# A change to a kernel

A Trainium2 kernel in raw Bass. Each change is traced through the code before it is run; then its result is given, and at the end why.

## The inputs

From the reference program:

~~~python
kernel_name = 'mk_perceiver_d2_seqx_r8_a295b5'
~~~

The reference program's inputs, by name, type and shape:

~~~text
x: float32 [16, 64, 512]
ctx_4096: float32 [16, 1601, 512]
L0_xattn_Wq: float32 [512, 512]
L0_xattn_Wk: float32 [512, 128]
L0_xattn_Wv: float32 [512, 128]
L0_xattn_Wo: float32 [512, 512]
L0_attn_A_log: float32 [512, 16]
L0_attn_D: float32 [512]
L0_attn_x_proj_w: float32 [48, 512]
L0_attn_dt_proj_w: float32 [512, 16]
L0_attn_dt_proj_b: float32 [512]
L0_ffn_w_gate: float32 [256, 512]
L0_ffn_s_wgate: float32 [256]
L0_ffn_w_up: float32 [256, 512]
L0_ffn_s_wup: float32 [256]
L0_ffn_w_down: float32 [512, 256]
L0_ffn_s_wdown: float32 [512]
L0_ffn_inv_gate: float32 [512]
L0_ffn_inv_up: float32 [512]
L0_ffn_inv_inter: float32 [256]
L1_xattn_Wq: float32 [1536, 512]
L1_xattn_Wk: float32 [384, 512]
L1_xattn_Wv: float32 [384, 512]
L1_xattn_Wo: float32 [512, 1536]
L1_attn_W_in: float32 [2048, 512]
L1_attn_conv_w: float32 [1024, 4]
L1_attn_conv_b: float32 [1024]
L1_attn_Wx: float32 [64, 1024]
L1_attn_dt_ln_w: float32 [32]
L1_attn_b_ln_w: float32 [16]
L1_attn_c_ln_w: float32 [16]
L1_attn_Wdt: float32 [1024, 32]
L1_attn_dt_bias: float32 [1024]
L1_attn_A: float32 [1024, 16]
L1_attn_D_param: float32 [1024]
L1_attn_W_out: float32 [512, 1024]
L1_ffn_W_base: float32 [512, 512]
L1_ffn_b_base: float32 [512]
L1_ffn_W_gate: float32 [8, 512]
L1_ffn_W_thr: float32 [512]
L1_ffn_b_thr: float32 [1]
L1_ffn_A_w: float32 [8, 16, 512]
L1_ffn_B_w: float32 [8, 512, 16]
~~~

## The kernel

This version passes the check below. Parts that the changes do not touch are left out, as marked.

~~~python
from contextlib import ExitStack
import concourse.bass as bass
from concourse import mybir
F32 = mybir.dt.float32
BF16 = mybir.dt.bfloat16
F32R = mybir.dt.float32r
ALU = mybir.AluOpType
ACT = mybir.ActivationFunctionType
AX_X = mybir.AxisListType.X
P = 128
B, S, D = 16, 64, 512
CTX = 1601
NPAIR = B // 2
# ... lines 14 to 21 left out
    def sb(self, name, shape, dt=F32):
        return self.ctx.enter_context(self.nc.sbuf_tensor(f"{self.tag}_{name}", shape, dt))
    def ps(self, name, shape, dt=F32):
        return self.ctx.enter_context(self.nc.psum_tensor(f"{self.tag}_{name}", shape, dt))
    def sem(self, name):
        s = self.ctx.enter_context(self.nc.semaphore(f"{self.tag}_{name}"))
        self.sems.append(s)
        return s
# ... lines 30 to 39 left out
        self.eng, self.sem, self.n = eng, sem, 0
# ... lines 41 to 48 left out
TOK = B * S
# ... lines 50 to 59 left out
        dch, ve_ready, rstd_ready = r.sem("dve_chain"), r.sem("ve_ready"), r.sem("rstd_ready")
# ... lines 61 to 102 left out
        self.nc, self.consts, self.X, self.XnT, self.bank = nc, consts, X, XnT, bank
# ... lines 104 to 152 left out
N_STATE = 16
# ... lines 154 to 158 left out
        self.C = r.sb("Cn", [P, NR, HALF])
# ... lines 160 to 167 left out
        n, half = first + q % N_STATE, q // N_STATE % 2
        return self.scratch[n:n + 1, bass.ts(half, HALF)].broadcast_to([P, HALF])
B_ON_PE = (0, 2)
def c_on_pool(half, n, c):
    return c in (1, 3) or c == 2 and n % 2 == 1
def scan_states(nc, consts, tag, delta, du, duT, b_col, A, rows, q0, CN, skip, skip_col, out, gate=None):
    with ExitStack() as stack:
# ... lines 175 to 225 left out
        with nc.Block() as block:
# ... lines 227 to 237 left out
            def _(act):
                def times_b(m, i):
# ... lines 240 to 242 left out
                    nc.scalar.activation(scaled[:, m % 3, i, :], duT[:, t, :], ACT.Copy,
                                         scale=b_col(t, m % N_STATE)).then_inc(scaled_ready, 1)
# ... lines 245 to 349 left out
            def _(pe):
# ... lines 351 to 361 left out
                def add(s):
# ... lines 363 to 371 left out
                    nc.tensor.matmul(acc[:, c, :], consts["ident"][:, :], product, start=(n == 0),
                                     stop=(n == N_STATE - 1)).then_inc(summed, 1)
# ... lines 374 to 380 left out
def project_out(nc, consts, tag, X, XnT, o_scratch, rec_scratch, Wo, heads, hd):
    G = 4
    QT = 256
    with ExitStack() as stack:
# ... lines 385 to 387 left out
        on = r.sb("on", [P, G, TOK])
        rec = r.sb("rec", [heads, G, TOK])
        sel = r.sb("sel", [heads, heads, hd])
        ps = r.ps("ps", [P, 4, 512])
# ... lines 392 to 398 left out
        with nc.Block() as block:
            @block.sync
            def _(sp):
                sp.dma_start(rec[:, :, :], rec_scratch).then_inc(rec_in, 16)
                for n in range(TOK // QT):
                    for half in range(2):
                        src = o_scratch[half].rearrange("(h r) g t -> h r g t", r=32)[:, 0:hd, :, bass.ts(n, QT)]
                        for h in range(heads // 2):
                            row = half_rows * half + hd * h
# ... lines 408 to 412 left out
                nc.gpsimd.tensor_copy(sel[:, :, :], consts["ident"][0:heads, 0:heads].unsqueeze(2)
                                      .broadcast_to([heads, heads, hd])).then_inc(sel_made, 1)
# ... lines 415 to 421 left out
            def _(dve):
                def add(t):
# ... lines 424 to 472 left out
def l0_attention(nc, consts, X, x_rows, ctx_in, Wq, Wk, Wv, k_scratch, q_scratch, o_scratch, den_scratch):
# ... lines 474 to 477 left out
    MROW = 2 * HD
# ... lines 479 to 506 left out
    with ExitStack() as stack:
# ... lines 508 to 515 left out
        VT = r.sb("VT", [P, 2, CH[0][1]])
        V = [r.sb("V0", [P, KT, H, HD + 1])]
# ... lines 518 to 523 left out
        pch, dch = r.sem("pool_chain"), r.sem("dve_chain")
        e_full, e_free = r.sem("e_full"), r.sem("e_free")
        x_full, x_free = r.sem("x_full"), r.sem("x_free")
# ... lines 527 to 556 left out
        def step_body(first):
# ... lines 558 to 627 left out
            def read_maxima(dve, link, b, g, between=None):
# ... lines 629 to 642 left out
                for o in range(2):
                    row = 64 * o + MROW
# ... lines 645 to 704 left out
            def first_batch():
                with nc.Block() as block:
# ... lines 707 to 770 left out
                    def _(dve):
                        link = Chain(dve, dch)
                        def split_weights(n, hi, lo):
                            raw = VT[:, n, :].rearrange("p (c n) -> p c n", c=DC)
# ... lines 775 to 837 left out
            def all_batches():
                N = STEPS * B
                with nc.Block() as block:
# ... lines 841 to 887 left out
                    def _(act):
# ... lines 889 to 894 left out
                        for n in range(N):
# ... lines 896 to 905 left out
                            nc.scalar.activation(probs[0:KW[k], n % NPR, :, :].rearrange("p h q -> p (h q)"),
                                                 psE[0:KW[k], :], ACT.Exp, scale=HD ** -0.5).then_inc(e_free, 1)
# ... lines 908 to 974 left out
        with ExitStack() as inner:
            q = Region(nc, inner, "A0")
            XnT = q.sb("XnT", [P, DC, TOK])
# ... lines 978 to 983 left out
            raw = [VT[:, n, :].rearrange("p (c n) -> p c n", c=DC) for n in range(2)]
            k0, w = CH[0]
            nc.sync.dma_start(raw[0], Wk.rearrange("(c p) n -> p c n", p=P)).then_inc(wk_loaded, 16)
# ... lines 987 to 992 left out
            nc.sync.dma_start(raw[1], Wv.rearrange("(c p) n -> p c n", p=P)).then_inc(wv_loaded, 16)
# ... lines 994 to 1004 left out
            norm = TileNorm(nc, q, consts, X, XnT, lambda t: psX[:, t % 4 // 2, t % 2, :])
# ... lines 1006 to 1013 left out
        psE = r.ps("psE", [P, HG * HQ])
        psX = r.ps("psX", [P, 2, 2, 512])
        psY = r.ps("psY", [P, 512])
# ... lines 1017 to 1028 stand in the diff
    with ExitStack() as stack:
        r = Region(nc, stack, "B")
        XnT = r.sb("XnT", [P, DC, TOK])
        wx = r.sb("wx", [P, DC, RN])
        wdt = r.sb("wdt", [R, D])
        A = r.sb("A", [P, CN, N_STATE])
        Dd = r.sb("Dd", [P, CN])
        bias = r.sb("bias", [P, CN])
        xpT = r.sb("xpT", [RN, TOK])
        delta = r.sb("delta", [P, CN, TOK])
        du = r.sb("du", [P, CN, TOK])
# ... lines 1040 to 1047 stand in the diff
                         (bias[:, :], dtb)):
            nc.sync.dma_start(dst, src).then_inc(loaded, 16)
        project(XnT)
        ffn_weights.load()
        rows = Rows(r, bc_scratch, 2 * N_STATE)
# ... lines 1053 to 1058 stand in the diff
                    sp.wait_ge(x_out, 2)
                    sp.dma_start(bc_scratch[:, :], xpT[R:RN, :]).then_inc(out_done, 16)
                    sp.wait_ge(out_done, 16)
                    for k in range(NR):
# ... lines 1063 to 1065 left out
                def _(pe):
                    pe.wait_ge(loaded, 80)
                    for half in range(2):
                        for c in range(DC):
# ... lines 1070 to 1090 stand in the diff
                def _(dve):
# ... lines 1092 to 1129 stand in the diff
        acc = r.ps("acc", [P, CN, TOK])
        with nc.Block() as block:
            @block.vector
            def _(dve):
                for t in range(NPAIR):
                    dve.wait_ge(t_full, t + 1)
                    nc.vector.tensor_tensor(X[:, t, :], acc[:, t // 2, bass.ts(t % 2, 512)], X[:, t, :],
                                            ALU.add)
            @block.tensor
            def _(pe):
                for t in range(NPAIR):
                    for c in range(CN):
                        last = nc.tensor.transpose(acc[:, t // 2, 512 * (t % 2) + P * c:512 * (t % 2) + P * c + P],
                                                   yT[:, c, bass.ts(t, P)], consts["ident"][:, :])
# ... lines 1144 to 1147 left out
class FfnWeights:
    I = 256
    IC = I // P
    def __init__(self, nc, stack, Wgu, Wd, vec):
        I, IC = self.I, self.IC
# ... lines 1153 to 1158 left out
        self.loaded, self.split, self.chain = r.sem("loaded"), r.sem("split"), r.sem("pool_chain")
# ... lines 1160 to 1164 left out
    def load(self):
        nc = self.nc
        Wgu, Wd, vec = self.sources
        for dst, src in ((self.gu[:, :, :, :], Wgu), (self.d[:, :, :], Wd),
                         (self.vec[:, :], vec.broadcast_to([P, 3 * D + 3 * self.I]))):
            nc.sync.dma_start(dst, src).then_inc(self.loaded, 16)
    def prepare(self, pool):
        nc = self.nc
        link = Chain(pool, self.chain)
        pool.wait_ge(self.loaded, 48)
        for raw, s, hi, lo, n in ((self.gu[:, 0], self.sgu[0], self.gu_hi[:, 0], self.gu_lo[:, 0], DC),
                                  (self.gu[:, 1], self.sgu[1], self.gu_hi[:, 1], self.gu_lo[:, 1], DC),
                                  (self.d[:, :, :], self.sd, self.d_hi[:, :, :], self.d_lo[:, :, :], self.IC)):
            link(nc.gpsimd.tensor_tensor(raw, raw, s.unsqueeze(1).broadcast_to([P, n, s.shape[-1]]), ALU.mult))
            link(nc.gpsimd.tensor_copy(hi, raw))
            nc.gpsimd.tensor_tensor(lo, raw, hi.bitcast(F32), ALU.subtract).then_inc(self.split, 1)
def l0_ffn(nc, consts, X, W):
    I, IC = W.I, W.IC
    LIMIT = 10.0
    T = NPAIR
    with ExitStack() as stack:
# ... lines 1186 to 1200 left out
        dch = r.sem("dve_chain")
# ... lines 1202 to 1209 left out
        with nc.Block() as block:
            @block.vector
            def _(dve):
                link = Chain(dve, dch)
                def statistics(t):
                    link(nc.vector.bn_stats(stats[:, t, :], X[:, t, :]))
                    link(nc.vector.bn_aggr(mv[:, t, :], stats[:, t, :]))
                    nc.vector.tensor_scalar(ve[:, t:t + 1], mv[:, t, 1:2], EPS, None, ALU.add).then_inc(ve_ready, 1)
                def normalise(t):
# ... lines 1219 to 1222 left out
                    nc.vector.tensor_scalar(xb[:, t % 2, :], X[:, t, :], mv[:, t, 0:1], rstd[:, t:t + 1],
                                            ALU.subtract, ALU.mult).then_inc(xb_ready, 1)
                    dve.wait_ge(xb_ready, t + 1)
                    if t == 0:
                        dve.wait_ge(W.loaded, 48)
# ... lines 1228 to 1242 left out
                def gated(t):
# ... lines 1244 to 1249 left out
                    nc.vector.scalar_tensor_tensor(gu[:, b, :], psG[:, b, I:2 * I], sc[:, t, 1:2], gu[:, b, :],
                                                   ALU.mult, ALU.mult).then_inc(gu_read, 1)
# ... lines 1252 to 1263 left out
                def add(t):
# ... lines 1265 to 1299 left out
            def _(act):
                def to_integers(t):
                    act.wait_ge(rs_ready, t + 1)
                    for g in range(2):
                        nc.scalar.activation(xs[:, t % 3, g, :], xs[:, t % 3, g, :], ACT.Copy, bias=ROUND,
                                             scale=rs[:, t, g:g + 1]).then_inc(rounded, 1)
# ... lines 1306 to 1318 left out
                def inner_to_integers(t):
                    act.wait_ge(rsi_ready, t + 1)
                    nc.scalar.activation(xi[:, t % 2, :], xi[:, t % 2, :], ACT.Copy, bias=ROUND,
                                         scale=rsi[:, t:t + 1]).then_inc(i_rounded, 1)
# ... lines 1323 to 1392 left out
def l1_attention(nc, consts, X, ctx_in, Wq, Wk, Wv, Wo, q_scratch, o_scratch, x_scratch, xn_scratch):
# ... lines 1394 to 1409 left out
    ident, identr = consts["ident"], consts["identr"]
# ... lines 1411 to 1432 left out
    with ExitStack() as stack:
# ... lines 1434 to 1454 left out
        V = r.sb("V", [P, NK, H, HD])
# ... lines 1456 to 1463 left out
        pch, dch, made = r.sem("pool_chain"), r.sem("dve_chain"), r.sem("made")
# ... lines 1465 to 1470 left out
        e_full, e_free, x_full, x_free = r.sem("e_full"), r.sem("e_free"), r.sem("x_full"), r.sem("x_free")
# ... lines 1472 to 1503 left out
        def split_queries(pool, link, j):
# ... lines 1505 to 1508 left out
            raw = Qraw.rearrange("p m t -> p (m t)")
# ... lines 1510 to 1602 left out
        with ExitStack() as inner:
# ... lines 1604 to 1606 left out
            x_out, q_full = q.sem("x_out"), q.sem("q_full")
            q_out = [q.sem(f"q_out{n}") for n in range(QS)]
            staged = [q.sem(f"staged{p}") for p in range(2)]
            XnT = V[:, :, :, :].rearrange("p k h d -> p (k h d)")[:, 0:DC * TOK].rearrange("p (c t) -> p c t", c=DC)
# ... lines 1611 to 2011 left out
def l1_mamba(nc, consts, X, a, bc_scratch):
    DI, R, KC = 1024, 32, 4
    C = DI // P
    RN = R + 2 * N_STATE
    RMS_EPS = 1e-6
    PADDED = S + KC - 1
    CG = 4
    with ExitStack() as stack:
# ... lines 2020 to 2029 stand in the diff
        with ExitStack() as inner:
            q = Region(nc, inner, "E1")
            NW = 2
            Xhi, Xlo = q.sb("Xhi", [P, DC, TOK], F32R), q.sb("Xlo", [P, DC, TOK], F32R)
# ... lines 2034 to 2045 stand in the diff
            wx_in, share_made, pch = q.sem("wx_in"), q.sem("share_made"), q.sem("pool_chain")
            eps_made = q.sem("eps_made")
            loaded, full, padded, dch = q.sem("loaded"), q.sem("full"), q.sem("padded"), q.sem("dve_chain")
            emptied = {"u": q.sem("emptied_u"), "g": q.sem("emptied_g")}
            convd, sig_u, sig_g, silu_u = q.sem("convolved"), q.sem("sig_u"), q.sem("sig_g"), q.sem("silu_u")
            w_in = [q.sem(f"w_in{c}") for c in range(C)]
            hi_made, lo_made, x_lo = q.sem("hi_made"), q.sem("lo_made"), q.sem("x_lo")
# ... lines 2053 to 2069 stand in the diff
                    def product(c, kind, half):
                        n = 2 * c + kind
                        if n >= 3 and half == 0:
# ... lines 2073 to 2076 left out
                                                        x[:, k, bass.ts(half, 512)],
                                                        start=(w is whi and x is Xhi and k == 0),
                                                        stop=(w is wlo and k == DC - 1))
# ... lines 2080 to 2088 stand in the diff
                    for half in range(2):
                        for t in range(4 * half, 4 * half + 4):
                            if t >= 4:
                                pe.wait_ge(x_lo, t - 3)
# ... lines 2093 to 2096 left out
                            product(0, kind, half)
                    for c in range(1, C):
                        pe.wait_ge(lo_made, c + 1)
# ... lines 2100 to 2114 stand in the diff
                    def drain(c):
                        act.wait_ge(full, 2 * c + 1)
                        if c >= 2:
                            act.wait_ge(convd, c - 1)
                        nc.scalar.activation(up[:, c % 2, :, KC - 1:PADDED],
                                             ps[:, 2 * c % 3, :].rearrange("p (b t) -> p b t", b=B), ACT.Copy
# ... lines 2121 to 2125 left out
                    def sigmoid_u(c):
                        act.wait_ge(convd, c + 1)
                        if c >= 2:
                            act.wait_ge(silu_u, c - 1)
                        nc.scalar.activation(eu[:, c % 2, :], U[:, c, :], ACT.Sigmoid).then_inc(sig_u, 1)
                    def high(c):
# ... lines 2132 to 2134 left out
                        nc.scalar.activation(whi[:, c % NW, :, :, :], raw[:, :, :, c, :], ACT.Copy).then_inc(hi_made, 1)
                    high(0)
                    for t in range(NPAIR // 2):
                        norm.out(act, t)
# ... lines 2139 to 2144 stand in the diff
                            high(c + 1)
                        drain(c)
                        if c:
                            sigmoid_u(c - 1)
                        sigmoid_gate(c)
                    sigmoid_u(C - 1)
                    act.wait_ge(lo_made, C)
                    for half in range(2):
                        act.wait_ge(x_full, half + 1)
# ... lines 2154 to 2163 stand in the diff
                        pool.wait_ge(hi_made, c + 1)
                        nc.gpsimd.tensor_tensor(wlo[:, c % NW, :, :, :], raw[:, :, :, c, :],
# ... lines 2166 to 2178 stand in the diff
                                                 compare_op=ALU.is_ge, fill=0.0, base=N_STATE - 1,
                                                 pattern=[[0, N_STATE]], channel_multiplier=-1))
                    nc.gpsimd.affine_select(out=share[R:RN, R + N_STATE:RN], in_=share[R:RN, R + N_STATE:RN],
# ... lines 2182 to 2188 stand in the diff
                        nc.gpsimd.tensor_tensor(U[:, c, :], U[:, c, :], eu[:, c % 2, :], ALU.mult).then_inc(silu_u, 1)
                @block.vector
                def _(dve):
                    def low(t):
                        dve.wait_ge(norm.t_out, t + 1)
                        nc.vector.tensor_tensor(Xlo[:, :, bass.ts(t, P)],
                                                norm.bank(t).rearrange("p (c n) -> p c n", c=DC),
                                                Xhi[:, :, bass.ts(t, P)].bitcast(F32), ALU.subtract).then_inc(x_lo, 1)
                    for half in range(2):
# ... lines 2198 to 2200 left out
                        norm.normalise(dve, first + 1)
                        for t in (first, first + 1):
                            norm.normalise(dve, t + 2)
# ... lines 2204 to 2210 stand in the diff
                        z = U[:, c, :].rearrange("p (b t) -> p b t", b=B)
                        link(nc.vector.tensor_scalar(z, up[:, c % 2, :, 0:S], cols[:, c, 0:1],
                                                     cols[:, c, cb:cb + 1], ALU.mult, ALU.add))
                        for k in range(1, KC - 1):
                            link(nc.vector.scalar_tensor_tensor(z, up[:, c % 2, :, k:k + S], cols[:, c, k:k + 1], z,
                                                                ALU.mult, ALU.add))
                        nc.vector.scalar_tensor_tensor(z, up[:, c % 2, :, KC - 1:KC - 1 + S],
                                                       cols[:, c, KC - 1:KC], z, ALU.mult, ALU.add).then_inc(convd, 1)
# ... lines 2219 to 2227 stand in the diff
        rows = Rows(r, bc_scratch, 2 * N_STATE * (C // CG))
        wout = r.sb("wout", [P, C, D])
        w_loaded = r.sem("w_loaded")
        nc.sync.dma_start(wout[:, :, :], a["L1_attn_W_out"]).then_inc(w_loaded, 16)
        for g in range(C // CG):
            with ExitStack() as inner:
# ... lines 2234 to 2239 stand in the diff
                z_made, delta_made, du_made, t_full, t_out = (q.sem("z_made"), q.sem("delta_made"), q.sem("du_made"),
                                                              q.sem("t_full"), q.sem("t_out"))
                ORDER = B_ON_PE + tuple(c for c in range(CG) if c not in B_ON_PE)
                with ExitStack() as first:
                    acc = first.enter_context(nc.psum_tensor(f"E3{g}_z", [P, CG, TOK], F32))
                    with nc.Block() as block:
# ... lines 2246 to 2253 left out
                        def _(pe):
                            for k, c in enumerate(ORDER):
                                if g == 0 and k == CG - 1:
# ... lines 2257 to 2269 stand in the diff
                                for t in range(NPAIR):
                                    last = nc.tensor.transpose(acc[:, c, bass.ts(t, P)], du[:, c, bass.ts(t, P)],
                                                               consts["ident"][:, :])
                                last.then_inc(duT_full, 1)
                        @block.scalar
                        def _(act):
                            for k, c in enumerate(ORDER):
                                act.wait_ge(z_full, k + 1)
                                nc.scalar.activation(du[:, c, :], acc[:, c, :], ACT.Abs,
                                                     bias=cols[:, CG * g + c, dtb:dtb + 1]).then_inc(abs_made, 1)
                            for k, c in enumerate(ORDER):
                                act.wait_ge(abs_made, k + 1)
                                nc.scalar.activation(du[:, c, :], du[:, c, :], ACT.Exp, scale=-1.0).then_inc(exp_made, 1)
                            for k, c in enumerate(ORDER):
                                act.wait_ge(exp_made, k + 1)
                                nc.scalar.activation(du[:, c, :], du[:, c, :], ACT.Ln, bias=1.0).then_inc(ln_made, 1)
                            for k, c in enumerate(B_ON_PE):
                                act.wait_ge(duT_full, k + 1)
                                nc.scalar.activation(duT[:, :, bass.ts(k, P)],
                                                     acc[:, c, :].rearrange("p (t n) -> p t n", n=P), ACT.Copy
                                                     ).then_inc(duT_out, 1)
                        @block.gpsimd
                        def _(pool):
                            for k, c in enumerate(ORDER):
                                if c not in B_ON_PE:
                                    pool.wait_ge(delta_made, k + 1)
                                    nc.gpsimd.tensor_tensor(du[:, c, :], delta[:, c, :], U[:, CG * g + c, :], ALU.mult)
                        @block.vector
                        def _(dve):
                            for k, c in enumerate(ORDER):
                                dve.wait_ge(abs_made, k + 1)
                                nc.vector.tensor_scalar(delta[:, c, :], acc[:, c, :],
                                                        cols[:, CG * g + c, dtb:dtb + 1], 0.0,
                                                        ALU.add, ALU.max).then_inc(z_made, 1)
                                if g == 0 and k == 0:
                                    dve.wait_ge(t_full, 1)
                                    nc.vector.tensor_copy(pr[:, :, :], acc[:, ORDER[-1], 0:NPAIR * RN].rearrange(
                                        "p (t n) -> p t n", n=RN)).then_inc(t_out, 1)
                            for k, c in enumerate(ORDER):
                                dve.wait_ge(z_made, k + 1)
                                dve.wait_ge(ln_made, k + 1)
                                nc.vector.tensor_tensor(delta[:, c, :], delta[:, c, :], du[:, c, :], ALU.add
                                                        ).then_inc(delta_made, 1)
                                if c in B_ON_PE:
                                    dve.wait_ge(delta_made, k + 1)
                                    nc.vector.tensor_tensor(du[:, c, :], delta[:, c, :], U[:, CG * g + c, :],
                                                            ALU.mult).then_inc(du_made, 1)
                    q.restart()
                chunk = slice(CG * g, CG * g + CG)
                scan_states(nc, consts, f"ES{g}", delta, du, duT, lambda t, n: pr[:, t, R + n:R + n + 1], A[:, chunk, :], rows, 2 * N_STATE * g, CG, U[:, chunk, :],
                            lambda c: cols[:, CG * g + c, Dcol:Dcol + 1], U[:, chunk, :], Gt[:, chunk, :])
        def project(XnT):
            with ExitStack() as inner:
# ... lines 2323 to 2326 left out
                with nc.Block() as block:
                    @block.vector
                    def _(dve):
                        for t in range(NPAIR):
                            dve.wait_ge(full, t + 1)
                            nc.vector.tensor_tensor(X[:, t, :], acc[:, t, :], X[:, t, :], ALU.add).then_inc(added, 1)
# ... lines 2333 to 2362 left out
def l1_ffn(nc, consts, X, a, project):
    E, R = 8, 16
    SCALING, MAX_THRESHOLD = 2.0, 0.125
    SM = E * R + E + 1
    with ExitStack() as stack:
        r = Region(nc, stack, "F")
        XnT = r.sb("XnT", [P, DC, TOK])
        wb = r.sb("wb", [P, DC, D])
        ws = r.sb("ws", [P, DC, SM])
# ... lines 2372 to 2374 left out
        loaded = r.sem("loaded")
# ... lines 2376 to 2378 left out
        for dst, src in pairs:
            nc.sync.dma_start(dst, src).then_inc(loaded, 16)
# ... lines 2381 to 2388 left out
        ps = r.ps("ps", [P, 8, 512])
        dch, s_full, lg_ready, ex_ready = r.sem("dve_chain"), r.sem("s_full"), r.sem("lg_ready"), r.sem("ex_ready")
# ... lines 2391 to 2495 left out
def program(nc, a, out):
    with ExitStack() as stack:
        r = Region(nc, stack, "all")
        X = r.sb("X", [P, NPAIR, D])
        ident = r.sb("ident", [P, P])
        identr = r.sb("identr", [P, P], F32R)
        minus_half = r.sb("minus_half", [P, 1])
        consts = {"ident": ident, "identr": identr, "minus_half": minus_half[:, :]}
# ... lines 2504 to 2506 left out
        with nc.Block() as block:
            @block.gpsimd
            def _(pool):
# ... lines 2510 to 2512 left out
                link(nc.gpsimd.affine_select(out=ident[:, :], in_=ident[:, :], compare_op=ALU.not_equal, fill=1.0,
                                             base=0, pattern=[[-1, P]], channel_multiplier=1))
# ... lines 2515 to 2577 left out
~~~

## The check

Each version is built for the chip and then run in the instruction-level simulator with its race detector on. The run must end, and the outputs must be finite and agree with the reference within bounds. A version can fail by a data race, a semaphore race, a deadlock, NaN or inf, wrong values, a read of memory that it has not written, or a refusal by the build. The simulator fills memory that was never written with NaN and refuses most reads of bytes that still belong to an earlier tile. The race detector takes semaphore waits and drains, with what follows from them, as order. Queue order serves between TensorE's matmuls and transposes, except in the row-tile case below; on another engine it does not order a compute instruction's write after an earlier compute instruction's read, whatever the distance. It also counts as data races, when nothing orders them, two engines on one PSUM bank and 32-partition quadrant, reads included; two matmuls from different row tiles of one tiling mode into one bank and quadrant; and two Pool instructions in which different Q7 cores both read or both write the same 16 partitions, the cores being counted from each operand's start partition. A wait on an engine's compute instruction covers its earlier compute instructions. Most reads of SBUF or PSUM bytes last written under another tensor's name are refused, padding included.

## Change 1, to the kernel above

~~~diff
--- before.py
+++ after.py
@@ -1017,12 +1017,6 @@
         psO = r.ps("psO", [P, 512])
         sums_cleared = r.sem("sums_cleared")
         step_body(False)
-def softplus(nc, act, a_sem, base, z, spare):
-    nc.scalar.activation(spare, z, ACT.Abs).then_inc(a_sem, 1)
-    act.wait_ge(a_sem, base + 1)
-    nc.scalar.activation(spare, spare, ACT.Exp, scale=-1.0).then_inc(a_sem, 1)
-    act.wait_ge(a_sem, base + 2)
-    nc.scalar.activation(spare, spare, ACT.Ln, bias=1.0).then_inc(a_sem, 1)
 def l0_mamba(nc, consts, X, A_log, Dw, xproj, dtw, dtb, bc_scratch, ffn_weights, project):
     R, CN = 16, D // P
     RN = R + 2 * N_STATE
@@ -1040,8 +1034,10 @@
         duT = r.sb("duT", [P, NPAIR, len(B_ON_PE) * P])
         Bt = r.sb("Bt", [P, NPAIR, RN])
         loaded, out_done = r.sem("loaded"), r.sem("out_done")
-        x_full, x_out, z_full, z_ready = r.sem("x_full"), r.sem("x_out"), r.sem("z_full"), r.sem("z_ready")
-        lnd, dch, ach = r.sem("lnd"), r.sem("dve_chain"), r.sem("act_chain")
+        x_full, x_out, z_full, ach = r.sem("x_full"), r.sem("x_out"), r.sem("z_full"), r.sem("act_chain")
+        abs_made, exp_made, ln_made = r.sem("abs_made"), r.sem("exp_made"), r.sem("ln_made")
+        z_made, delta_made, du_made, b_out = r.sem("z_made"), r.sem("delta_made"), r.sem("du_made"), r.sem("b_out")
+        ORDER = B_ON_PE + tuple(c for c in range(CN) if c not in B_ON_PE)
         t_full = r.sem("t_full")
         b_full, duT_full, duT_out = r.sem("b_full"), r.sem("duT_full"), r.sem("duT_out")
         for dst, src in ((wx[:, :, :], xproj), (wdt[:, :], dtw), (A[:, :, :], A_log), (Dd[:, :], Dw),
@@ -1053,6 +1049,8 @@
         with ExitStack() as inner:
             q = Region(nc, inner, "B1")
             ps = q.ps("ps", [P, 8, 512])
+            def z_of(c):
+                return ps[:, 2 * c:2 * c + 2, :].rearrange("p a n -> p (a n)")
             with nc.Block() as block:
                 @block.sync
                 def _(sp):
@@ -1070,21 +1068,23 @@
                             last = nc.tensor.matmul(ps[0:RN, half, :], wx[:, c, :], XnT[:, c, bass.ts(half, 512)],
                                                     start=(c == 0), stop=(c == DC - 1))
                         last.then_inc(x_full, 1)
-                    for c in range(CN):
+                    pe.wait_ge(x_out, 2)
+                    for k, c in enumerate(ORDER):
+                        if k == CN - 1:
+                            pe.wait_ge(b_out, 1)
                         for half in range(2):
-                            pe.wait_ge(x_out, 2)
-                            nc.tensor.matmul(ps[:, 2 * c + half, :], wdt[:, bass.ts(c, P)],
-                                             xpT[0:R, bass.ts(half, 512)], start=True, stop=True).then_inc(z_full, 1)
-                    pe.wait_ge(z_ready, 2)
-                    for t in range(NPAIR):
-                        last = nc.tensor.transpose(ps[:, 2, RN * t:RN * t + RN], xpT[:, bass.ts(t, P)],
-                                                   consts["ident"][0:RN, 0:RN])
-                    last.then_inc(b_full, 1)
+                            last = nc.tensor.matmul(ps[:, 2 * c + half, :], wdt[:, bass.ts(c, P)],
+                                                    xpT[0:R, bass.ts(half, 512)], start=True, stop=True)
+                        last.then_inc(z_full, 1)
+                        if k == 0:
+                            for t in range(NPAIR):
+                                last = nc.tensor.transpose(ps[:, 2 * ORDER[-1], RN * t:RN * t + RN],
+                                                           xpT[:, bass.ts(t, P)], consts["ident"][0:RN, 0:RN])
+                            last.then_inc(b_full, 1)
                     for k, c in enumerate(B_ON_PE):
-                        pe.wait_ge(z_ready, CN)
-                        pe.wait_ge(dch, 2 * c + 2)
+                        pe.wait_ge(du_made, k + 1)
                         for t in range(NPAIR):
-                            last = nc.tensor.transpose(ps[:, 4 + 2 * k + t // 4, bass.ts(t % 4, P)],
+                            last = nc.tensor.transpose(ps[:, 2 * c + t // 4, bass.ts(t % 4, P)],
                                                        du[:, c, bass.ts(t, P)], consts["ident"][:, :])
                         last.then_inc(duT_full, 1)
                 @block.vector
@@ -1092,38 +1092,50 @@
                     for half in range(2):
                         dve.wait_ge(x_full, half + 1)
                         nc.vector.tensor_copy(xpT[:, bass.ts(half, 512)], ps[0:RN, half, :]).then_inc(x_out, 1)
-                    for c in range(CN):
-                        dve.wait_ge(z_full, 2 * c + 2)
-                        nc.vector.tensor_scalar(delta[:, c, :], ps[:, 2 * c:2 * c + 2, :].rearrange("p a n -> p (a n)"),
-                                                bias[:, c:c + 1], None, ALU.add).then_inc(z_ready, 1)
-                    for c in range(CN):
-                        dve.wait_ge(lnd, 3 * (c + 1))
-                        nc.vector.scalar_tensor_tensor(delta[:, c, :], delta[:, c, :], 0.0, du[:, c, :], ALU.max,
-                                                       ALU.add).then_inc(dch, 1)
-                        dve.wait_ge(dch, 2 * c + 1)
-                        nc.vector.tensor_tensor(du[:, c, :], delta[:, c, :], XnT[:, c, :], ALU.mult).then_inc(dch, 1)
-                        if c == 0:
+                    for k, c in enumerate(ORDER):
+                        dve.wait_ge(abs_made, k + 1)
+                        nc.vector.tensor_scalar(delta[:, c, :], z_of(c), bias[:, c:c + 1], 0.0, ALU.add, ALU.max
+                                                ).then_inc(z_made, 1)
+                        if k == 0:
                             dve.wait_ge(b_full, 1)
-                            nc.vector.tensor_copy(Bt[:, :, :], ps[:, 2, 0:NPAIR * RN].rearrange("p (t n) -> p t n", n=RN)
-                                                  ).then_inc(duT_out, 1)
-                        if c - 1 in B_ON_PE:
-                            k = B_ON_PE.index(c - 1)
-                            dve.wait_ge(duT_full, k + 1)
-                            nc.vector.tensor_copy(duT[:, :, bass.ts(k, P)],
-                                                  ps[:, 4 + 2 * k:6 + 2 * k, :].rearrange("p a (b n) -> p (a b) n", n=P)
-                                                  ).then_inc(duT_out, 1)
+                            nc.vector.tensor_copy(Bt[:, :, :], ps[:, 2 * ORDER[-1], 0:NPAIR * RN].rearrange(
+                                "p (t n) -> p t n", n=RN)).then_inc(b_out, 1)
+                    for k, c in enumerate(ORDER):
+                        dve.wait_ge(z_made, k + 1)
+                        dve.wait_ge(ln_made, k + 1)
+                        nc.vector.tensor_tensor(delta[:, c, :], delta[:, c, :], du[:, c, :], ALU.add
+                                                ).then_inc(delta_made, 1)
+                        if c in B_ON_PE:
+                            dve.wait_ge(delta_made, k + 1)
+                            nc.vector.tensor_tensor(du[:, c, :], delta[:, c, :], XnT[:, c, :], ALU.mult
+                                                    ).then_inc(du_made, 1)
                 @block.gpsimd
                 def _(pool):
                     ffn_weights.prepare(pool)
+                    for k, c in enumerate(ORDER):
+                        if c not in B_ON_PE:
+                            pool.wait_ge(delta_made, k + 1)
+                            nc.gpsimd.tensor_tensor(du[:, c, :], delta[:, c, :], XnT[:, c, :], ALU.mult)
                 @block.scalar
                 def _(act):
                     act.wait_ge(loaded, 80)
                     nc.scalar.activation(A[:, :, :], A[:, :, :], ACT.Exp).then_inc(ach, 1)
                     act.wait_ge(ach, 1)
                     nc.scalar.mul(A[:, :, :], A[:, :, :], -1.0)
-                    for c in range(CN):
-                        act.wait_ge(z_ready, c + 1)
-                        softplus(nc, act, lnd, 3 * c, delta[:, c, :], du[:, c, :])
+                    for k, c in enumerate(ORDER):
+                        act.wait_ge(z_full, k + 1)
+                        nc.scalar.activation(du[:, c, :], z_of(c), ACT.Abs, bias=bias[:, c:c + 1]).then_inc(abs_made, 1)
+                    for k, c in enumerate(ORDER):
+                        act.wait_ge(abs_made, k + 1)
+                        nc.scalar.activation(du[:, c, :], du[:, c, :], ACT.Exp, scale=-1.0).then_inc(exp_made, 1)
+                    for k, c in enumerate(ORDER):
+                        act.wait_ge(exp_made, k + 1)
+                        nc.scalar.activation(du[:, c, :], du[:, c, :], ACT.Ln, bias=1.0).then_inc(ln_made, 1)
+                    for k, c in enumerate(B_ON_PE):
+                        act.wait_ge(duT_full, k + 1)
+                        nc.scalar.activation(duT[:, :, bass.ts(k, P)],
+                                             ps[:, 2 * c:2 * c + 2, :].rearrange("p a (b n) -> p (a b) n", n=P), ACT.Copy
+                                             ).then_inc(duT_out, 1)
             q.restart()
         yT = delta
         scan_states(nc, consts, "BS", delta, du, duT, lambda t, n: Bt[:, t, R + n:R + n + 1], A, rows, 0, CN, XnT, lambda c: Dd[:, c:c + 1], yT)
@@ -2020,10 +2032,12 @@
         r = Region(nc, stack, "E")
         U = r.sb("U", [P, C, TOK])
         Gt = r.sb("Gt", [P, C, TOK])
-        PT = r.sb("PT", [RN, TOK])
+        PT_AT = 225248
+        PT = nc.alloc_sbuf_tensor_at("E_PT", [P, TOK], F32, offset=PT_AT)
+        PS = r.sb("PS", [P, TOK], F32R)
         A = r.sb("A", [P, C, N_STATE])
         cols = r.sb("cols", [P, C, KC + 3])
-        wdt = r.sb("wdt", [R, DI])
+        ws = r.sb("ws", [P, DI], F32R)
         duT = r.sb("duT", [P, NPAIR, len(B_ON_PE) * P])
         pr = r.sb("pr", [P, NPAIR, RN])
         Dcol, dtb, cb = KC + 2, KC + 1, KC
@@ -2034,12 +2048,17 @@
             raw = q.sb("raw", [P, DC, 2, C, P])
             whi, wlo = q.sb("whi", [P, NW, DC, 2, P], F32R), q.sb("wlo", [P, NW, DC, 2, P], F32R)
             up = q.sb("up", [P, 2, B, PADDED])
-            eu = q.sb("eu", [P, 2, TOK])
-            wx = q.sb("wx", [P, C, RN])
-            share = q.sb("share", [RN, RN])
-            lnw, eps = q.sb("lnw", [RN, 1]), q.sb("eps", [RN, 1])
+            eu = duT[:, :, :].rearrange("p t n -> p (t n)").rearrange("p (n t) -> p n t", n=2)
+            wdt = q.sb("wdt", [P, DI])
+            wx = q.sb("wx", [P, C, P])
+            share = q.sb("share", [RN, P])
+            lnw, eps, early = q.sb("lnw", [P, 1]), q.sb("eps", [P, 1]), q.sb("early", [P, 1])
             sq = raw[0:RN, 0, 0, :, :].rearrange("p c n -> p (c n)")
-            rms = raw[0:RN, 1, 0, :, :].rearrange("p c n -> p (c n)")
+            rms = raw[:, 1, 0, :, :].rearrange("p c n -> p (c n)")
+            COPIES = (0, RN, RN + R)
+            wdt_zero, ws_hi, ws_made, pt_made, ps_hi = (q.sem("wdt_zero"), q.sem("ws_hi"), q.sem("ws_made"),
+                                                        q.sem("pt_made"), q.sem("ps_hi"))
+            wdt_in, silu_last = q.sem("wdt_in"), q.sem("silu_last")
             GROUPS = ((0, R), (R, R + N_STATE), (R + N_STATE, RN))
             x_full, sq_made, ms_full, ln_made, rms_made = (q.sem("x_full"), q.sem("sq_made"), q.sem("ms_full"),
                                                            q.sem("ln_made"), q.sem("rms_made"))
@@ -2053,17 +2072,23 @@
             for c in range(C):
                 nc.sync.dma_start(raw[:, :, :, c, :], a["L1_attn_W_in"].rearrange(
                     "p k (e c n) -> p k e c n", e=2, c=C)[:, :, :, c, :]).then_inc(w_in[c], 16)
-            nc.sync.dma_start(wx[:, :, :], a["L1_attn_Wx"]).then_inc(wx_in, 16)
+            nc.sync.dma_start(wx[:, :, 0:RN], a["L1_attn_Wx"]).then_inc(wx_in, 16)
+            for row in COPIES[1:]:
+                nc.sync.dma_start(wx[:, :, row:row + R], a["L1_attn_Wx"][:, :, 0:R]).then_inc(wx_in, 16)
+                nc.sync.dma_start(lnw[row:row + R, :], a["L1_attn_dt_ln_w"].rearrange("o n -> n o")).then_inc(wx_in, 16)
             for (lo, hi), name in zip(GROUPS, ("dt", "b", "c")):
                 nc.sync.dma_start(lnw[lo:hi, :], a[f"L1_attn_{name}_ln_w"].rearrange("o n -> n o")).then_inc(wx_in, 16)
+            for row in COPIES:
+                nc.sync.dma_start(wdt[row:row + R, :], a["L1_attn_Wdt"]).then_inc(wdt_in, 16)
             pairs = ((A[:, :, :], a["L1_attn_A"]),
-                     (cols[:, :, :], a["L1_attn_cols"]), (wdt[:, :], a["L1_attn_Wdt"]))
+                     (cols[:, :, :], a["L1_attn_cols"]))
             for dst, src in pairs:
                 nc.sync.dma_start(dst, src).then_inc(loaded, 16)
             ps = q.ps("ps", [P, 3, TOK])
             psx = q.ps("psx", [P, TOK])
             norm = TileNorm(nc, q, consts, X, Xhi,
                             lambda t: (psx if t % 4 // 2 else ps[:, 2, :])[:, bass.ts(t % 2, 512)])
+            assert nc.sbuf_base <= PT_AT
             with nc.Block() as block:
                 @block.tensor
                 def _(pe):
@@ -2080,9 +2105,12 @@
                         if half:
                             last.then_inc(full, 1)
                     def x_product(c):
-                        pe.wait_ge(silu_u, c + 1)
+                        if c < C - 1:
+                            pe.wait_ge(silu_u, c + 1)
+                        else:
+                            pe.wait_ge(silu_last, 1)
                         for half in range(2):
-                            last = nc.tensor.matmul(psx[0:RN, bass.ts(half, 512)], wx[:, c, :],
+                            last = nc.tensor.matmul(psx[:, bass.ts(half, 512)], wx[:, c, :],
                                                     U[:, c, bass.ts(half, 512)], start=(c == 0), stop=(c == C - 1))
                             if c == C - 1:
                                 last.then_inc(x_full, 1)
@@ -2100,15 +2128,17 @@
                         for kind in range(2):
                             for half in range(2):
                                 product(c, kind, half)
-                        if c == 1:
-                            pe.wait_ge(wx_in, 64)
-                        x_product(c - 1)
+                        if c == 2:
+                            pe.wait_ge(wx_in, 16 * 8)
+                        if c >= 2:
+                            x_product(c - 2)
+                    x_product(C - 2)
                     x_product(C - 1)
                     pe.wait_ge(share_made, 1)
                     pe.wait_ge(emptied["g"], C - 1)
                     for half in range(2):
                         pe.wait_ge(sq_made, half + 1)
-                        nc.tensor.matmul(ps[0:RN, 1, bass.ts(half, 512)], share[:, :], sq[:, bass.ts(half, 512)],
+                        nc.tensor.matmul(ps[:, 1, bass.ts(half, 512)], share[:, :], sq[:, bass.ts(half, 512)],
                                          start=True, stop=True).then_inc(ms_full, 1)
                 @block.scalar
                 def _(act):
@@ -2139,6 +2169,9 @@
                     high(1)
                     for t in range(NPAIR // 2, NPAIR):
                         norm.out(act, t)
+                    act.wait_ge(wdt_in, 48)
+                    act.wait_ge(wdt_zero, 1)
+                    nc.scalar.activation(ws[:, :], wdt[:, :], ACT.Copy).then_inc(ws_hi, 1)
                     act.wait_ge(padded, 1)
                     for c in range(C):
                         if 1 <= c < C - 1:
@@ -2154,10 +2187,15 @@
                         nc.scalar.activation(sq[:, bass.ts(half, 512)], psx[0:RN, bass.ts(half, 512)], ACT.Square
                                              ).then_inc(sq_made, 1)
                     act.wait_ge(eps_made, 1)
+                    nc.scalar.activation(early[:, :], eps[:, :], ACT.Ln)
                     act.wait_ge(ms_full, 2)
-                    nc.scalar.activation(rms, ps[0:RN, 1, :], ACT.Ln, bias=eps[:, :]).then_inc(ln_made, 1)
+                    nc.scalar.activation(rms, ps[:, 1, :], ACT.Ln, bias=eps[:, :]).then_inc(ln_made, 1)
                     act.wait_ge(ln_made, 1)
                     nc.scalar.activation(rms, rms, ACT.Exp, scale=-0.5).then_inc(rms_made, 1)
+                    for half in range(2):
+                        act.wait_ge(pt_made, half + 1)
+                        nc.scalar.activation(PS[:, bass.ts(half, 512)], PT[:, bass.ts(half, 512)], ACT.Copy
+                                             ).then_inc(ps_hi, 1)
                 @block.gpsimd
                 def _(pool):
                     def low(c):
@@ -2166,13 +2204,17 @@
                                                 whi[:, c % NW, :, :, :].bitcast(F32), ALU.subtract).then_inc(lo_made, 1)
                     nc.gpsimd.memset(up[:, :, :, :], 0.0).then_inc(padded, 1)
                     nc.gpsimd.memset(eps[:, :], RMS_EPS).then_inc(eps_made, 1)
+                    pool.wait_ge(eps_made, 1)
+                    nc.gpsimd.memset(wdt[R:RN, :], 0.0).then_inc(wdt_zero, 1)
+                    pool.wait_ge(wdt_zero, 1)
                     norm.power_of(pool, range(0, NPAIR // 2))
                     low(0)
                     norm.power_of(pool, range(NPAIR // 2, NPAIR))
                     low(1)
                     link = Chain(pool, pch)
                     link(nc.gpsimd.memset(share[0:R, :], 0.0))
-                    link(nc.gpsimd.memset(share[0:R, 0:R], 1.0 / R))
+                    for row in COPIES:
+                        link(nc.gpsimd.memset(share[0:R, row:row + R], 1.0 / R))
                     link(nc.gpsimd.memset(share[R:RN, :], 0.0))
                     link(nc.gpsimd.memset(share[R:RN, R:RN], 1.0 / N_STATE))
                     link(nc.gpsimd.affine_select(out=share[R:RN, R:R + N_STATE], in_=share[R:RN, R:R + N_STATE],
@@ -2182,7 +2224,10 @@
                                             compare_op=ALU.is_ge, fill=0.0, base=-N_STATE,
                                             pattern=[[0, N_STATE]], channel_multiplier=1).then_inc(share_made, 1)
                     pool.wait_ge(share_made, 1)
-                    for c in range(C):
+                    pool.wait_ge(ws_hi, 1)
+                    link(nc.gpsimd.tensor_tensor(ws[RN:RN + R, :], wdt[RN:RN + R, :], ws[RN:RN + R, :].bitcast(F32),
+                                                 ALU.subtract))
+                    for c in range(C - 1):
                         if c + 2 < C:
                             low(c + 2)
                         pool.wait_ge(sig_u, c + 1)
@@ -2204,7 +2249,7 @@
                             low(t)
                         low(first + 2)
                         low(first + 3)
-                    dve.wait_ge(loaded, 16 * 3)
+                    dve.wait_ge(loaded, 16 * 2)
                     link = Chain(dve, dch)
                     for c in range(C):
                         dve.wait_ge(emptied["u"], c + 1)
@@ -2219,9 +2264,20 @@
                         dve.wait_ge(sig_g, c + 1)
                         nc.vector.tensor_tensor(Gt[:, c, :], ps[:, (2 * c + 1) % 3, :], Gt[:, c, :], ALU.mult
                                                 ).then_inc(emptied["g"], 1)
-                    dve.wait_ge(wx_in, 64)
+                    dve.wait_ge(sig_u, C)
+                    nc.vector.tensor_tensor(U[:, C - 1, :], U[:, C - 1, :], eu[:, (C - 1) % 2, :], ALU.mult
+                                            ).then_inc(silu_last, 1)
+                    dve.wait_ge(wx_in, 16 * 8)
                     dve.wait_ge(rms_made, 1)
-                    nc.vector.scalar_tensor_tensor(PT[:, :], psx[0:RN, :], lnw[:, 0:1], rms, ALU.mult, ALU.mult)
+                    for half in range(2):
+                        nc.vector.scalar_tensor_tensor(PT[:, bass.ts(half, 512)], psx[:, bass.ts(half, 512)],
+                                                       lnw[:, 0:1], rms[:, bass.ts(half, 512)], ALU.mult, ALU.mult
+                                                       ).then_inc(pt_made, 1)
+                    for half in range(2):
+                        dve.wait_ge(ps_hi, half + 1)
+                        rest = slice(RN + R, P)
+                        nc.vector.tensor_tensor(PS[rest, bass.ts(half, 512)], PT[rest, bass.ts(half, 512)],
+                                                PS[rest, bass.ts(half, 512)].bitcast(F32), ALU.subtract)
             q.restart()
         out_done = r.sem("out_done")
         nc.sync.dma_start(bc_scratch[:, :], PT[R:RN, :]).then_inc(out_done, 16)
@@ -2234,6 +2290,7 @@
                 q = Region(nc, inner, f"E3{g}")
                 delta = q.sb("delta", [P, CG, TOK])
                 du = q.sb("du", [P, CG, TOK])
+                assert nc.sbuf_base <= PT_AT
                 duT_full, duT_out = q.sem("duT_full"), q.sem("duT_out")
                 z_full, abs_made, exp_made, ln_made = (q.sem("z_full"), q.sem("abs_made"), q.sem("exp_made"),
                                                        q.sem("ln_made"))
@@ -2257,13 +2314,14 @@
                                     pe.wait_ge(t_out, 1)
                                 for half in range(2):
                                     last = nc.tensor.matmul(acc[:, c, bass.ts(half, 512)],
-                                                            wdt[:, bass.ts(CG * g + c, P)],
-                                                            PT[0:R, bass.ts(half, 512)], start=True, stop=True)
+                                                            ws[:, bass.ts(CG * g + c, P)],
+                                                            PS[:, bass.ts(half, 512)], start=True, stop=True)
                                 last.then_inc(z_full, 1)
                                 if g == 0 and k == 0:
                                     for t in range(NPAIR):
                                         last = nc.tensor.transpose(acc[:, ORDER[-1], bass.ts(t, RN)],
-                                                                   PT[:, bass.ts(t, P)], consts["ident"][0:RN, 0:RN])
+                                                                   PT[0:RN, bass.ts(t, P)],
+                                                                   consts["ident"][0:RN, 0:RN])
                                     last.then_inc(t_full, 1)
                             for k, c in enumerate(B_ON_PE):
                                 pe.wait_ge(du_made, k + 1)
~~~

### Trace

1. Hunks in order.
   - `softplus` is removed.
   - l0_mamba semaphores become `abs_made`, `exp_made`, `ln_made`, `z_made`, `delta_made`, `du_made`, `b_out`, with `ORDER`.
   - `z_of(c)` names PSUM banks 2c and 2c+1.
   - PE: z products follow ORDER, B transposes go to bank 6, duT transposes to banks 2c and 2c+1.
   - DVE, Pool and ACT are rewritten to match.
   - l1_mamba: `PT` sits at byte 225248; `PS` and `ws` are F32R; `eu` aliases `duT`; `wdt`, `wx`, `share`, `lnw`, `eps` are widened; `early` is new.
   - Loads: `wx_in` gets 8 DMAs, `wdt_in` 3, `loaded` 2.
   - `x_product` lags by two; the last silu moves to DVE.
   - `rms`, `PT` and `PS` cover 128 rows.
   - E3 multiplies `ws` by `PS`.

2. l0 PE. B_ON_PE is (0, 2) and CN is 4, so ORDER is (0, 2, 1, 3). The x projection used banks 0 and 1, and `pe.wait_ge(x_out, 2)` means DVE has read both. k=0 writes banks 0, 1 and z_full becomes 1. Eight 48-column transposes then fill 384 columns of bank 6. k=1 uses banks 4, 5 and k=2 uses 2, 3. k=3 uses 6, 7 after `pe.wait_ge(b_out, 1)`, when DVE has copied Bt. No bank is rewritten under a reader here.

3. Do ACT and DVE meet on a z bank? ACT reads z_of(c) after z_full k+1. DVE reads the same banks only after `dve.wait_ge(abs_made, k + 1)`. During k=0 DVE holds banks 0, 1 and 6 while ACT may hold 4, 5. Separate banks throughout. The z banks become duT banks after `pe.wait_ge(du_made, k + 1)`. du_made comes after DVE passed z_made k+1, which follows ACT's Abs. So both readers are finished, and ACT's evacuation waits for duT_full.

4. l0 SBUF chains. ACT writes du[:, c] with Abs, then Exp after abs_made k+1, then Ln after exp_made k+1. DVE adds after z_made and ln_made k+1. For c = 0 and 2 it overwrites du after its own delta_made. Pool handles c = 1 and 3 after delta_made 3 and 4, so the DVE read of du has ended. max(z+b, 0) + ln(1+exp(-|z+b|)) is softplus. ACT waits `loaded, 80` before using bias, and DVE inherits that through abs_made.

5. Could l0 lock up? PE at k=3 needs b_out, which needs abs_made 1 and b_full, both from k=0. Pool's `prepare` comes first, but nothing in the printed block waits on Pool. Every chain runs forward. Lines 1063 to 1065 and 1144 to 1147 are hidden; no use of the removed semaphores is visible.

6. PT placement. 225248 + 4096 = 229344, and trn2's 224 KiB is 229376, so it ends 32 bytes inside. Could ordinary tensors cover it while it is live? The program's X, ident and identr take 17408 B plus the small minus_half. E takes 65536 + 4096 + 512 + 224 + 4096 + 8192 + 2048 = 84704. E1 takes 32768 + 32768 + 16384 + 8576 + 4096 + 4096 + 512 and three small columns, about 99200. The sum is near 201300 before TileNorm, whose buffers are hidden. About 7 KiB remains once the 16 KiB DMA-descriptor scratch is taken off, and `assert nc.sbuf_base <= PT_AT` guards both E1 and E3. E's persistent size is unchanged: PS replaces PT and ws replaces wdt. The scan may reach those bytes, but PT's last compute reads are in the g=0 block before it. The DMA from PT into bc_scratch raises out_done; its wait is in unprinted lines. The Trainium skill names that DMA-descriptor scratch of 16 KiB.

7. Widened operands: who writes each row? R=32 and RN=64, so COPIES is (0, 64, 96). wdt rows 0:32, 64:96 and 96:128 come from DMA, and 32:64 from the Pool memset. ACT waits `wdt_in, 48` and `wdt_zero, 1`, so all 128 rows are written. wx columns 0:64, 64:96 and 96:128 are loaded. lnw rows 64:96, 96:128, 0:32, 32:48 and 48:64 are loaded. DMA count: 1 + 4 + 3 = 8, agreeing with 16 * 8 at both waits. share is zeroed on both row groups and then filled; its dt rows feed columns 0:32, 64:96 and 96:128.

8. Pool cores. eps spans all cores, while `wdt[R:RN, :]` starts at 32 and is taken by cores counted from there. Do they cross unordered? `pool.wait_ge(eps_made, 1)` stands before it and `pool.wait_ge(wdt_zero, 1)` after. The ws subtraction starts at partition 64: `pool.wait_ge(share_made, 1)` stands before, and the link, whose printed use is as a self-wait, after. The new share memsets are linked too. Both sides are ordered.

9. Is `pool.wait_ge(ws_hi, 1)` a cycle? ACT reaches the ws copy after high(0), norm.out 0..3, high(1) and norm.out 4..7. Pool has already issued both power_of calls, low(0) and low(1). No needed Pool work lies after the wait.

10. x_product lag. At c=2 PE issues x_product(0) after silu_u 1, at c=7 x_product(5), then 6 after silu_u 7, then 7 after silu_last. Pool's `range(C - 1)` gives exactly seven increments, and low(c+2) for c=0..5 still reaches lo_made 8. DVE's last silu waits `sig_u, C`; ACT's sigmoid 7 waited convd 8, so U[:, 7] is complete. sigmoid_u(7) rewrites eu slot 1 after silu_u 6, which is c=5's use. psx was earlier a norm bank; silu_u 1 follows convd, and DVE's norm reads precede that.

11. Tail. The share product writes ps slot 1. The last tenant is n=13, the gate of c=6, released by emptied["g"] 7. ACT waits lo_made C before writing sq and rms over raw. rms spans all 128 partitions, and the share product gives all 128 outputs. `early` takes Ln of 1e-6, finite and never read. DVE writes PT after rms_made, ACT writes PS after pt_made, and DVE subtracts rows 96:128 after ps_hi. Two SBUF inputs both start at 96, one quadrant, so the Trainium skill's VectorE hang condition is not met.

12. Arithmetic in E3: rows 0:32 give hi·hi, rows 32:64 multiply zero weights by finite PT, rows 64:96 give weight-lo·x-hi, and rows 96:128 give weight-hi·x-lo. Only lo·lo is lost. Both operands are F32R, written as F32R by ACT, Pool or DVE. Transposes now read PT[0:RN] with a 64-row identity, 512 columns into one bank.

13. eu as duT: 8 × 256 = 2048 elements is 2 × 1024, under one name. E3's ACT rewrites duT before the scan reads it. `loaded` now totals 32, and DVE waits 16 * 2; another wait in a hidden line cannot be checked.

14. No fault was found on the printed lines. The riskiest access is PT at the fixed offset, closed by the two assertions and the 229344 end. Hidden lines and that allocation call carry the remaining doubt. The forecast is a pass.

Verdict before the run: it passes the check (chance of passing: 85 in 100).

### Result

The version passed the check. It also gave the right result on a Trainium2 chip.

## Why change 1 passed

A near version failed with a data race:

~~~text
RaceCondition: Serialization hazard (Pool instruction with Q7 core 2 writing SBUF partitions 32-47 then Pool instruction with Q7 core 0 writing SBUF partitions 32-47): the earlier instruction is Pool instruction #558 and engine Pool is only synchronized with Pool instructions through #556 when the current instruction issues; two Q7 cores both reading, or both writing, the same 16 SBUF partitions at the same time can corrupt data and hang the Pool engine (seen on trn2 hardware). Make the Pool engine wait for the earlier instruction's completion before it issues the current one.
Earlier instruction:
[cut]
~~~

From that version to this one:

~~~diff
--- before.py
+++ after.py
@@ -2059,5 +2059,5 @@
             wdt_zero, ws_hi, ws_made, pt_made, ps_hi = (q.sem("wdt_zero"), q.sem("ws_hi"), q.sem("ws_made"),
                                                         q.sem("pt_made"), q.sem("ps_hi"))
-            wdt_in = q.sem("wdt_in")
+            wdt_in, silu_last = q.sem("wdt_in"), q.sem("silu_last")
             GROUPS = ((0, R), (R, R + N_STATE), (R + N_STATE, RN))
             x_full, sq_made, ms_full, ln_made, rms_made = (q.sem("x_full"), q.sem("sq_made"), q.sem("ms_full"),
@@ -2106,5 +2106,8 @@
                             last.then_inc(full, 1)
                     def x_product(c):
-                        pe.wait_ge(silu_u, c + 1)
+                        if c < C - 1:
+                            pe.wait_ge(silu_u, c + 1)
+                        else:
+                            pe.wait_ge(silu_last, 1)
                         for half in range(2):
                             last = nc.tensor.matmul(psx[:, bass.ts(half, 512)], wx[:, c, :],
@@ -2202,5 +2205,7 @@
                     nc.gpsimd.memset(up[:, :, :, :], 0.0).then_inc(padded, 1)
                     nc.gpsimd.memset(eps[:, :], RMS_EPS).then_inc(eps_made, 1)
+                    pool.wait_ge(eps_made, 1)
                     nc.gpsimd.memset(wdt[R:RN, :], 0.0).then_inc(wdt_zero, 1)
+                    pool.wait_ge(wdt_zero, 1)
                     norm.power_of(pool, range(0, NPAIR // 2))
                     low(0)
@@ -2262,5 +2267,5 @@
                     dve.wait_ge(sig_u, C)
                     nc.vector.tensor_tensor(U[:, C - 1, :], U[:, C - 1, :], eu[:, (C - 1) % 2, :], ALU.mult
-                                            ).then_inc(silu_u, 1)
+                                            ).then_inc(silu_last, 1)
                     dve.wait_ge(wx_in, 16 * 8)
                     dve.wait_ge(rms_made, 1)
~~~

The easiest place to break is the Pool queue around the new `nc.gpsimd.memset(wdt[R:RN, :], 0.0)`. Its operand starts at partition 32, so, with cores counted from the operand's start, core 0 writes partitions 32-47. The neighbouring `memset(eps[:, :], RMS_EPS)` starts at 0, and its core 2 writes those same partitions. The checker's stated rule counts that as a race even though the two write different tensors.

Two lines keep it right: `pool.wait_ge(eps_made, 1)` before the memset and `pool.wait_ge(wdt_zero, 1)` after it. The second separates it from the norm work that follows.

The near version lacks both waits. Its message names core 2 then core 0 writing partitions 32-47, with Pool synchronized only through #556 when #558 is the earlier instruction. The pair is likely the eps memset followed by the wdt memset, since the full instructions are cut.

The near version also let DVE's last silu increment `silu_u`, which Pool increments too; this version gives it `silu_last`. The printed message does not speak of that difference, and what it alone would do is not run.

The trace in hindsight. The forecast was right. Step 8 decided it: it asked about the Pool cores, quoted both waits and closed the place where the near version failed. Step 10 counted seven `silu_u` increments and the single `silu_last`, which the printed `range(C - 1)` confirms, though it did not name two engines on one semaphore as the risk. Recounted, 225248 + 4096 = 229344 and 1 + 4 + 3 = 8 hold, and the 84704 bytes for E hold. Steps 5, 6 and 13 rested partly on left-out lines (the removed semaphores, TileNorm's buffers and the `out_done` wait, another `loaded` wait); the pass settles these for the check, and the right result on the chip agrees. Step 14 ranked PT's offset as riskiest, where the near version's run points to step 8.

To carry over. When a Pool instruction on an operand starting at a nonzero partition is added beside Pool work starting at 0, map the cores from each operand's start and look for a completion wait on both sides, even when the tensors differ.
